# A change to a kernel

A Trainium2 kernel in Tile for eight cores. Each change is traced through the code before it is run; then its result is given, and at the end why.

## The inputs

From the reference program:

~~~python
kernel_name = 'mk_conv_preact_d1_conv_nhwc128_34a615'
_drawn_inputs = setup_float32
def setup_float32(seed: int = 0):
    np.random.seed(seed)
    _w = jnp.asarray
    def _rec_inputs():
        import jax
        import jax.numpy as jnp
        _gk = jax.random.key(0)
        x = -1.904e-05 + 0.9999 * jax.random.normal(jax.random.fold_in(_gk, 1), (8, 200, 288, 128), jnp.float32)
        return x
    x = _rec_inputs()
    def _L0_conv_setup():
        import jax, jax.numpy as jnp
        import numpy as np
        B, N, L, D, K = (8, 200, 288, 128, 128)
        key = jax.random.key(0)
        ks = jax.random.split(key, 6)
        s = 1.0 / np.sqrt(D)
        return {'X': jax.random.normal(ks[0], (B, N, L, D), dtype=jnp.float32), 'pattern': jax.random.normal(ks[1], (K, D), dtype=jnp.float32), 'Wq': jax.random.normal(ks[2], (D, D), dtype=jnp.float32) * s, 'bq': jax.random.normal(ks[3], (D,), dtype=jnp.float32) * s, 'Wk': jax.random.normal(ks[4], (D, D), dtype=jnp.float32) * s, 'bk': jax.random.normal(ks[5], (D,), dtype=jnp.float32) * s}
    _L0_conv_all = _L0_conv_setup()
    _L0_conv_in = {k: v for k, v in _L0_conv_all.items() if k in ('pattern', 'Wq', 'bq', 'Wk', 'bk', )}
    del _L0_conv_all
    return {
        "x": x,
        "L0_conv_pattern": _L0_conv_in["pattern"],
        "L0_conv_Wq": _L0_conv_in["Wq"],
        "L0_conv_bq": _L0_conv_in["bq"],
        "L0_conv_Wk": _L0_conv_in["Wk"],
        "L0_conv_bk": _L0_conv_in["bk"],
    }
def setup_float32(seed=0):
    import zlib
    import numpy as np
    out = dict(_drawn_inputs(seed))
    spreads = {}
    factors = {'L0_conv_bq': 4.64, 'L0_conv_bk': 8.0}
    for name, (base, spread) in spreads.items():
        noise = np.random.default_rng([zlib.crc32(name.encode()), seed]).standard_normal(out[name].shape)
        drawn = base * np.exp(spread * noise) if base else spread * noise
        out[name] = jnp.asarray(drawn.astype(out[name].dtype))
    for name, factor in factors.items():
        out[name] = (out[name] * factor).astype(out[name].dtype)
    return out
def setup_inputs():
    return {k: jnp.asarray(v).astype(jnp.bfloat16) for k, v in setup_float32(0).items()}
~~~

## The kernel

This version passes the check below.

~~~python
import concourse.bass as bass
from concourse import mybir
from concourse.masks import make_identity
from concourse.libnrt import (
    PhysicalAddress,
    get_dma_mask_from_physical,
    logical_to_physical_core_id,
)
BF = mybir.dt.bfloat16
F32 = mybir.dt.float32
ACTF = mybir.ActivationFunctionType
ALU = mybir.AluOpType
AX = mybir.AxisListType
CORES = 8
ALL = [list(range(CORES))]
B, TOK, D, K = 8, 57600, 128, 128
LOC = TOK // CORES
NT = LOC // 128
MAIN = CORES * NT * 128
NG = 32
EPS = 1e-5
CH = [8] * 7
NOSYNC = mybir.DependencyInfo(mybir.DependencyClass.NoSync, mybir.DependencyReason.DATA)
SYNC = mybir.DependencyInfo(mybir.DependencyClass.Sync, mybir.DependencyReason.DATA)
def input_shard_spec():
    return {}
def _route(arm, to_rank):
    rank = arm.logical % CORES
    dst = logical_to_physical_core_id(arm.logical - rank + to_rank, arm.node_id_4, trn_type="TRN2")
    pa = PhysicalAddress.from_phys(dst, node_id=arm.node_id_4)
    return dict(
        pid=pa.pnc,
        routing_id=pa.rid,
        dma_engine_mask=get_dma_mask_from_physical(arm.pa.phys, dst),
    )
def _lanes_from(arm, to_rank):
    return bin(_route(arm, to_rank)["dma_engine_mask"]).count("1")
def _lanes_into(arm, from_rank):
    rank = arm.logical % CORES
    src = logical_to_physical_core_id(arm.logical - rank + from_rank, arm.node_id_4, trn_type="TRN2")
    return bin(get_dma_mask_from_physical(src, arm.pa.phys)).count("1")
def kernel(tc, ins, outs):
    nc = tc.nc
    out = outs[0].rearrange("b h w d -> b (h w) d")
    xin = ins["x"].rearrange("b h w d -> b (h w) d")
    pid = nc.sync.partition_id()
    is0 = pid == 0
    not0 = pid != 0
    is1 = pid == 1
    base = nc.sync.snap(pid * (NT * 128))
    from contextlib import ExitStack
    with ExitStack() as es:
        const = es.enter_context(tc.sbuf_pool(name="const", bufs=1))
        xpool = es.enter_context(tc.sbuf_pool(name="xpool", bufs=5))
        spool = es.enter_context(tc.sbuf_pool(name="spool", bufs=3))
        work = es.enter_context(tc.sbuf_pool(name="work", bufs=4))
        lpool = es.enter_context(tc.sbuf_pool(name="land", bufs=5))
        small = es.enter_context(tc.sbuf_pool(name="small", bufs=2))
        ps1 = es.enter_context(tc.psum_pool(name="ps1", bufs=1))
        ps2 = es.enter_context(tc.psum_pool(name="ps2", bufs=2))
        class InOrder:
            def __init__(self, engine):
                self.engine = engine
            def __getattr__(self, name):
                verb = getattr(self.engine, name)
                return lambda *args, **kwargs: tc.keep_in_program_order(verb(*args, **kwargs))
        PE, ACT, DVE = InOrder(nc.tensor), InOrder(nc.scalar), InOrder(nc.vector)
        misc = ps1.tile([128, 512], F32, name="misc")
        nmp_of = [misc[:, 64 * (i + 1) : 64 * (i + 2)].bitcast(BF) for i in range(2)]
        z_of = [misc[:, 8 * i : 8 * i + 4] for i in range(2)]
        gms = ps1.tile([128, 512], F32, name="gm")
        gm_of = [gms[:, 256 * i : 256 * i + 129] for i in range(2)]
        pr, px = misc[:, 256 : 256 + 2 * NG], misc[:, 384:386]
        with tc.collective(replica_groups=ALL, shared_outs=[], sems=24, stream="ring") as cc:
            cc.wait_entry_barrier(synchronizes=[])
        x_tiles, stats, gathered, sums, mines = {}, {}, {}, {}, {}
        pushes = []
        def load(s, t0, t1, step, after=None):
            if t0 == 0:
                x_tiles[s] = xpool.tile([128, NT, D], BF, name="x")
            src = xin[s, bass.ds(base, NT * 128), :].rearrange("(p t) d -> p t d", p=128)
            for q in range(t0, t1, step):
                t = slice(q, min(q + step, t1))
                one = nc.sync.dma_start(out=x_tiles[s][:, t], in_=src[:, t])
                if after is not None:
                    tc.add_manual_dep(one.ins, after.ins.name, SYNC, reason="load order")
        def load_piece(s, p):
            if p == 0:
                x_tiles[s] = xpool.tile([128, NT, D], BF, name="x")
            t = slice(8 * p, 8 * p + 8)
            src = xin[s, bass.ds(base, NT * 128), :].rearrange("(p t) d -> p t d", p=128)
            nc.sync.dma_start(out=x_tiles[s][:, t], in_=src[:, t], cond=not0)
            stage = spool.tile([128, 8, D], BF, name="stage")
            src0 = xin[s, 0 : NT * 128, :].rearrange("(p t) d -> p t d", p=128)
            nc.sync.dma_start(out=stage[:], in_=src0[:, t], cond=is1)
            pushes.append((x_tiles[s][:, t], stage))
        nc.scalar.preload_act_table_set("natural_log_exp_and_others")
        xl = const.tile([128, 2, D], BF, name="xl")
        nc.sync.dma_start(
            out=xl[:], in_=xin[bass.ds(pid, 1), MAIN:TOK, :].rearrange("s (p t) d -> p (s t) d", p=128)
        )
        load(0, 0, 48, 16)
        load(0, 48, NT, 8)
        wq = const.tile([128, 128], BF, name="wq")
        wk = const.tile([128, 128], BF, name="wk")
        pat = const.tile([128, 128], BF, name="pat")
        bqb = const.tile([128, 1], BF, name="bqb")
        bkb = const.tile([128, 1], BF, name="bkb")
        nc.scalar.dma_start(out=wk[:], in_=ins["L0_conv_Wk"][:, :])
        nc.scalar.dma_start(out=pat[:], in_=ins["L0_conv_pattern"][:, :])
        nc.scalar.dma_start(out=wq[:], in_=ins["L0_conv_Wq"][:, :])
        nc.scalar.dma_start(out=bqb[:], in_=ins["L0_conv_bq"][:].rearrange("(d o) -> d o", o=1))
        nc.scalar.dma_start(out=bkb[:], in_=ins["L0_conv_bk"][:].rearrange("(d o) -> d o", o=1))
        load(1, 0, 35, 14)
        ones = const.tile([128, 128], BF, name="ones")
        DVE.memset(ones[:], 1.0)
        ident = const.tile([128, 128], BF, name="ident")
        make_identity(nc, ident[:])
        ident32 = const.tile([128, 128], F32, name="ident32")
        DVE.tensor_copy(out=ident32[:], in_=ident[:])
        signs = const.tile([CORES, 2], F32, name="signs")
        DVE.memset(signs[:, 0:1], -1.0)
        DVE.memset(signs[:, 1:2], 1.0)
        eps = const.tile([128, 1], F32, name="eps")
        DVE.memset(eps[:], EPS)
        gmat = const.tile([128, NG], F32, name="gmat")
        DVE.tensor_reduce(
            out=gmat[:], in_=ident32[:].rearrange("p (g c) -> p g c", c=4), axis=AX.X, op=ALU.add
        )
        DVE.tensor_scalar(gmat[:], gmat[:], 1.0 / (TOK * 4), None, op0=ALU.mult)
        own = const.tile([128, B], F32, name="own")
        DVE.memset(own[:], 0.0)
        vpid = nc.vector.partition_id()
        DVE.memset(own[:, bass.ds(vpid, 1)], 1.0)
        stl = const.tile([128, 2], F32, name="stl")
        DVE.memset(stl[:], 0.0)
        sel = const.tile([128, 4, 128], BF, name="sel")
        nmx = []
        for i in range(3):
            t = const.tile([128, 128], BF, name=f"nmx{i}")
            DVE.memset(t[:], 0.0)
            nmx.append(t)
        def square(gm, tile, start, stop):
            PE.matmul(gm[:, 0:128], lhsT=tile, rhs=tile, start=start, stop=stop, skip_group_check=True)
            PE.matmul(gm[:, 128:129], lhsT=tile, rhs=ones[:, 0:1], start=False, stop=stop, skip_group_check=True)
        def gram(s, t0, t1):
            for j in range(t0, t1):
                square(gm_of[s % 2], x_tiles[s][:, j, :], j == 0, j == NT - 1)
        def sums_in(gm):
            v = small.tile([128, 2], F32, name="v")
            dg = small.tile([128, 128], F32, name="dg")
            DVE.tensor_copy(out=v[:, 0:1], in_=gm[:, 128:129])
            DVE.tensor_tensor(out=dg[:], in0=gm[:, 0:128], in1=ident32[:], op=ALU.mult)
            DVE.tensor_reduce(out=v[:, 1:2], in_=dg[:], axis=AX.X, op=ALU.add)
            return v
        def by_group(v):
            for c in range(2):
                PE.matmul(pr[0:1, c * NG : (c + 1) * NG], lhsT=v[:, c : c + 1], rhs=gmat[:], start=True, stop=True)
        def sums_out(s):
            by_group(sums.pop(s))
            mine = small.tile([1, 2 * D], F32, name="mine")
            sums[-1] = DVE.scalar_tensor_tensor(
                out=mine[:].rearrange("p (g c) -> p g c", c=4),
                in0=lmine[:].unsqueeze(2).to_broadcast([1, 2 * NG, 4]),
                scalar=own[0:1, s : s + 1],
                in1=pr[0:1, 0 : 2 * NG].unsqueeze(2).to_broadcast([1, 2 * NG, 4]),
                op0=ALU.mult,
                op1=ALU.add,
            )
            mines[s] = mine
        def share(s, behind=False):
            every = small.tile([CORES, 2 * D], F32, name="every")
            past = [i for i in nc.cur_bb.bb.instructions if i.engine == mybir.EngineType.Pool][-1]
            with tc.collective(replica_groups=ALL, shared_outs=[every[:]], sems=1, stream="stats") as cc:
                if behind:
                    tc.add_manual_dep(cc.barrier_signals[0], past.name, NOSYNC, reason="behind the sends")
                inc = cc.remote_dma_broadcast_einops(
                    every[:], mines.pop(s)[:], remote_sem=cc.sems[0], repeat="R p f -> S (R p) f"
                )
                cc.wait_inc(cc.sems[0], inc, acquire=[every[:]])
                gathered[s] = every
                return cc.last_trigger
        def finish_stats(s):
            every = gathered.pop(s)
            for c in range(2):
                PE.matmul(px[:, c : c + 1], lhsT=every[:, c * D : (c + 1) * D], rhs=signs[:, c : c + 1], start=True, stop=True)
            yield
            st = const.tile([128, 2], F32, name=f"st{s}")
            m = small.tile([128, 2], F32, name="m")
            var = small.tile([128, 1], F32, name="var")
            DVE.tensor_copy(out=m[:], in_=px)
            DVE.scalar_tensor_tensor(
                out=var[:], in0=m[:, 0:1], scalar=m[:, 0:1], in1=m[:, 1:2], op0=ALU.mult, op1=ALU.subtract
            )
            DVE.tensor_scalar(var[:], var[:], -1.0, 0.0, op0=ALU.mult, op1=ALU.max)
            ACT.activation(out=var[:], in_=var[:], func=ACTF.Ln, bias=eps[:, 0:1])
            ACT.activation(out=st[:, 0:1], in_=var[:], func=ACTF.Exp, scale=-0.5)
            ACT.activation(out=st[:, 1:2], in_=st[:, 0:1], func=ACTF.Identity, scale=m[:, 0:1])
            stats[s] = st
            yield
            DVE.scalar_tensor_tensor(
                out=stl[:], in0=st[:], scalar=own[:, s : s + 1], in1=stl[:], op0=ALU.mult, op1=ALU.add
            )
        pcount = [0]
        def stage_transpose(g):
            n, x = g["n"], g["x"]
            xT = ps1.tile([128, 4, 128], BF, name="xT")
            for i in range(n):
                PE.transpose(xT[:, i, :], x[:, g["j0"] + i, :], ident[:])
            g["xT"] = xT
        def stage_norm(g):
            n, xT, st = g["n"], g["xT"], g["st"]()
            g["xh"] = xh = work.tile([128, 4, 128], BF, name="xh")
            ACT.activation(out=xh[:, 0:n], in_=xT[:, 0:n], func=ACTF.Identity, bias=st[:, 1:2], scale=st[:, 0:1])
        def stage_max(g):
            n, xh = g["n"], g["xh"]
            L = ps2.tile([128, 4, 128], F32, name="L")
            PE.matmul(
                L[:, 0:n], lhsT=ones[:], rhs=c2[:, 0 : n * 128], start=True, stop=False, skip_group_check=True
            )
            for i in range(n):
                PE.matmul(
                    L[:, i], lhsT=xh[:, i], rhs=a0[:], start=False, stop=i == n - 1, skip_group_check=True
                )
            nm = nmx[g["idx"] % 3]
            DVE.tensor_reduce(out=nm[:, 0:n], in_=L[:, 0:n], axis=AX.X, op=ALU.max, negate=True)
        def stage_exp(g, work_between):
            n, xh, nm = g["n"], g["xh"], nmx[g["idx"] % 3]
            nmp = nmp_of[g["idx"] % 2]
            PE.transpose(nmp, nm[:], ident[:])
            nmT = work.tile([128, 128], BF, name="nmT")
            ACT.copy(out=nmT[:], in_=nmp)
            LT = ps1.tile([128, 4, 128], F32, name="LT")
            PE.matmul(LT[:, 0:n], lhsT=a0[:], rhs=xh[:, 0:n], start=True, stop=False, skip_group_check=True)
            work_between()
            for i in range(n):
                PE.matmul(
                    LT[:, i], lhsT=sel[:, i, :], rhs=nmT[:], start=False, stop=i == n - 1, skip_group_check=True
                )
            g["wT"] = wT = work.tile([128, 4, 128], BF, name="wT")
            ACT.activation(out=wT[:, 0:n], in_=LT[:, 0:n], func=ACTF.Exp, bias=c0[:, 0:1])
        def stage_out(g):
            n, wT, x, res = g["n"], g["wT"], g["x"], g["res"]
            O = ps2.tile([128, 4, 128], F32, name="O")
            Z = z_of[g["idx"] % 2]
            for i in range(n):
                PE.matmul(O[:, i], lhsT=wT[:, i], rhs=pat[:], start=True, stop=True)
                PE.matmul(Z[:, i : i + 1], lhsT=wT[:, i], rhs=ones[:, 0:1], start=True, stop=True)
            rz = work.tile([128, 4], F32, name="rz")
            DVE.reciprocal(out=rz[:, 0:n], in_=Z[:, 0:n])
            for i in range(n):
                DVE.scalar_tensor_tensor(
                    out=res[:, g["r0"] + i], in0=O[:, i], scalar=rz[:, i : i + 1], in1=x[:, g["j0"] + i],
                    op0=ALU.mult, op1=ALU.add,
                )
        def send(res, n, store, push=False, last=False):
            land = lpool.tile([128, CORES - 1, n, 128], BF, name="land")
            shared = [land[:]]
            if push:
                xn, stage = pushes.pop(0)
                shared.append(xn)
            stream = pcount[0] % 3
            pcount[0] += 1
            with tc.collective(
                replica_groups=ALL, shared_outs=shared, sems=3 if push else 2, stream=stream, alternate_barrier_sems=True,
            ) as cc:
                for arm in tc.SwitchCoreId([mybir.EngineType.Pool]):
                    rank = arm.logical % CORES
                    if rank == 0:
                        got = [land[:]]
                        cc.wait_entry_barrier(synchronizes=[land[:]])
                        total = 16 * (CORES - 1)
                        if push:
                            total += _lanes_into(arm, 1)
                            got.append(xn)
                        cc.wait_inc(cc.sems[0], total, acquire=got)
                    else:
                        arrive, sent = cc.sems[0:2]
                        route, lanes = _route(arm, 0), _lanes_from(arm, 0)
                        parts = 16 // lanes
                        for q in range(parts):
                            t = slice(q * n // parts, (q + 1) * n // parts)
                            cc.remote_dma(land[:, rank - 1, t], res[:, t], remote_sem=arrive, local_sem=sent, **route)
                        cc.wait_inc(sent, 16, acquire_for_writing=[res[:, 0:n]], block_collective=last)
                        if rank == 1 and push:
                            cc.remote_dma(xn, stage[:], remote_sem=arrive, local_sem=cc.sems[2], **route)
                            cc.wait_inc(cc.sems[2], lanes, acquire_for_writing=[stage[:]], block_collective=last)
            store(res, land)
        def store_main(s, t0, n):
            view = out[s, 0:MAIN, :].rearrange("(r p t) d -> p r t d", r=CORES, p=128)
            def go(res, land):
                nc.sync.dma_start(out=view[:, 0, t0 : t0 + n, :], in_=res[:, 0:n], cond=is0, cond_hint=True)
                nc.sync.dma_start(out=view[:, 1:CORES, t0 : t0 + n, :], in_=land[:], cond=is0, cond_hint=True)
            return go
        def store_left(res, land):
            tail = out[:, MAIN:TOK, :].rearrange("s (p t) d -> p s t d", p=128)
            nc.sync.dma_start(out=tail[:, 0], in_=res[:, 0:2], cond=is0, cond_hint=True)
            nc.sync.dma_start(out=tail[:, 1:CORES], in_=land[:], cond=is0, cond_hint=True)
        def warm(n):
            t = ps2.tile([128, 4, 128], F32, name="O")
            for i in range(n):
                PE.matmul(t[:, 0], lhsT=ones[:], rhs=ones[:], start=True, stop=True)
        warm(34)
        wkT = const.tile([128, 128], F32, name="wkT")
        patT = const.tile([128, 128], F32, name="patT")
        wq32 = const.tile([128, 128], F32, name="wq32")
        pkT = const.tile([128, 128], F32, name="pkT")
        a0 = const.tile([128, 128], BF, name="a0")
        bq32 = const.tile([128, 128], F32, name="bq32")
        bk32 = const.tile([128, 1], F32, name="bk32")
        c0 = const.tile([128, 1], F32, name="c0")
        c2 = const.tile([128, 512], BF, name="c2")
        isq = 1.0 / float(D) ** 0.5
        tp = ps1.tile([128, 4, 128], BF, name="xT")
        for i, (src, dst) in enumerate(((wk, wkT), (pat, patT))):
            PE.transpose(tp[:, i, :], src[:], ident[:])
            DVE.tensor_copy(out=dst[:], in_=tp[:, i, :])
        DVE.tensor_copy(out=bk32[:], in_=bkb[:])
        warm(6)
        gml = ps1.tile([128, 4, 128], F32, name="LT")[:].rearrange("p t k -> p (t k)")
        for t in range(2):
            square(gml, xl[:, t, :], t == 0, t == 1)
        warm(4)
        pk = ps2.tile([128, 4, 128], F32, name="L")
        PE.matmul(pk[:, 0, :], lhsT=wkT[:], rhs=patT[:], start=True, stop=True)
        DVE.tensor_scalar(pkT[:], pk[:, 0, :], bk32[:, 0:1], isq, op0=ALU.add, op1=ALU.mult)
        DVE.tensor_copy(out=wq32[:], in_=wq[:])
        DVE.tensor_copy(out=bq32[:], in_=bqb[:, 0:1].to_broadcast([128, 128]))
        vl = sums_in(gml)
        gram(0, 0, 10)
        pa0 = ps2.tile([128, 4, 128], F32, name="L")
        PE.matmul(pa0[:, 0, :], lhsT=wq32[:], rhs=pkT[:], start=True, stop=True)
        DVE.tensor_copy(out=a0[:], in_=pa0[:, 0, :])
        pc0 = ps2.tile([128, 4, 128], F32, name="L")
        PE.matmul(pc0[:, 0, :], lhsT=pkT[:], rhs=bq32[:], start=True, stop=True)
        DVE.tensor_copy(out=c0[:], in_=pc0[:, 0, 0:1])
        pc2 = ps2.tile([128, 4, 128], F32, name="O")
        PE.matmul(pc2[:, 0, :], lhsT=bq32[:], rhs=pkT[:], start=True, stop=True)
        by_group(vl)
        lmine = const.tile([1, 2 * NG], F32, name="lmine")
        DVE.tensor_copy(out=lmine[:], in_=pr[0:1, 0 : 2 * NG])
        chi = const.tile([128, 128], BF, name="chi")
        clo = const.tile([128, 128], F32, name="clo")
        crow = const.tile([128, 128], F32, name="crow")
        DVE.tensor_copy(out=chi[:], in_=pc2[:, 0, :])
        DVE.tensor_tensor(out=clo[:], in0=pc2[:, 0, :], in1=chi[:], op=ALU.subtract)
        DVE.tensor_scalar(clo[:], clo[:], ident32[:, 1:2], None, op0=ALU.mult)
        DVE.scalar_tensor_tensor(
            out=crow[:], in0=chi[:], scalar=ident32[:, 0:1], in1=clo[:], op0=ALU.mult, op1=ALU.add
        )
        DVE.tensor_copy(
            out=c2[:].rearrange("p (r k) -> p r k", r=4), in_=crow[:].unsqueeze(1).to_broadcast([128, 4, 128])
        )
        for i in range(4):
            DVE.tensor_copy(out=sel[:, i, :], in_=ident[:, i : i + 1].to_broadcast([128, 128]))
        gram(0, 10, NT)
        sums[0] = sums_in(gm_of[0])
        sums_out(0)
        share(0)
        trigger = sums.pop(-1)
        load(1, 35, NT, 11, after=trigger)
        load(2, 0, 32, 16, after=trigger)
        groups = []
        first = []
        for s in range(B):
            t0 = 0
            first.append(len(groups))
            sizes = [8] * 7
            if s == 0:
                sizes = [2, 2, 4, 4, 4] + [8] * 5
            if s == B - 1:
                sizes = [8] * 6 + [4, 4]
            for k, n in enumerate(sizes):
                if s == B - 1 and k == 1:
                    groups.append(dict(x=xl, st=lambda: stl, j0=0, n=2, r0=0, send=dict(n=2, store=store_left)))
                for g in range(0, n, 4):
                    groups.append(dict(s=s, st=lambda s=s: stats[s], j0=t0 + g, n=min(4, n - g), r0=g))
                groups[-1]["send"] = dict(n=n, store=store_main(s, t0, n))
                t0 += n
        pieces = [(4 + p, 2, 4 + p) for p in range(3)]
        pieces += [(8 + 2 * p, 3 + p // 7, p % 7) for p in range(35)]
        rides = [i + 2 for i, _, _ in pieces]
        for i, g in enumerate(groups):
            g["idx"] = i
            if "send" in g:
                g["send"]["last"] = i >= len(groups) - 17
                if "s" in g and rides and i + 3 >= rides[0]:
                    g["send"]["push"] = True
                    rides.pop(0)
        assert not rides
        def fill():
            yield
            yield
            done = None
            for s in range(2, B):
                of = 13
                for q in range(of):
                    if done is not None:
                        sums_out(done)
                        done = None
                    gram(s, NT * q // of, NT * (q + 1) // of)
                    if q == of - 1:
                        sums[s] = sums_in(gm_of[s % 2])
                        done = s
                    yield
            sums_out(done)
        filler = fill()
        def advance(stage, i, work_between=lambda: next(filler, None)):
            if not 0 <= i < len(groups):
                return
            g = groups[i]
            if stage == 0:
                if "s" in g:
                    g["x"] = x_tiles[g["s"]]
                stage_transpose(g)
            elif stage == 1:
                stage_max(g)
            elif stage == 2:
                stage_exp(g, work_between)
            else:
                if g["r0"] == 0:
                    g["res"] = work.tile([128, 8, 128], BF, name="res")
                else:
                    g["res"] = groups[i - 1]["res"]
                stage_out(g)
                if "send" in g:
                    send(g["res"], **g["send"])
        def norm(i):
            if 0 <= i < len(groups):
                stage_norm(groups[i])
        advance(0, 0)
        gram(1, 0, 12)
        warm(12)
        steps = finish_stats(0)
        next(steps)
        next(steps)
        norm(0)
        gram(1, 12, 28)
        warm(8)
        advance(1, 0)
        advance(0, 1)
        norm(1)
        gram(1, 28, 35)
        advance(2, 0, lambda: gram(1, 35, 40))
        advance(1, 1)
        advance(0, 2)
        norm(2)
        gram(1, 40, 45)
        advance(3, 0)
        advance(2, 1, lambda: gram(1, 45, 50))
        advance(1, 2)
        advance(0, 3)
        norm(3)
        gram(1, 50, NT)
        sums[1] = sums_in(gm_of[1])
        advance(3, 1)
        for _ in steps:
            pass
        for i in range(4, len(groups) + 3):
            for at, s, p in pieces:
                if i == at:
                    load_piece(s, p)
            advance(0, i)
            norm(i)
            advance(1, i - 1)
            advance(2, i - 2)
            if i == 4:
                sums_out(1)
            if i > 4:
                advance(3, i - 3)
            if i == 6:
                share(1, behind=True)
            for s in range(2, B):
                if i == 19 + 13 * (s - 2):
                    share(s, behind=True)
            for s in range(1, B):
                if i == first[s] - 4:
                    steps = finish_stats(s)
                if first[s] - 4 <= i <= first[s] - 2:
                    next(steps, None)
~~~

## The check

Each version is built for the chip and then run in the instruction-level simulator with its race detector on. The run must end, and the outputs must be finite and agree with the reference within bounds. A version can fail by a data race, a semaphore race, a deadlock, NaN or inf, wrong values, a read of memory that it has not written, or a refusal by the build. The simulator fills memory that was never written with NaN and refuses most reads of bytes that still belong to an earlier tile. Tile gives a tile its slot at its first write; tiles of one tag take their slots in the order in which the code first writes them, while other ready work may be reordered; a deadlock over slots is found when the kernel is built. The race detector takes semaphore waits and drains, with what follows from them, as order. Queue order serves between TensorE's matmuls and transposes, except in the row-tile case below; on another engine it does not order a compute instruction's write after an earlier compute instruction's read, whatever the distance. It also counts as data races, when nothing orders them, two engines on one PSUM bank and 32-partition quadrant, reads included; two matmuls from different row tiles of one tiling mode into one bank and quadrant; and two Pool instructions in which different Q7 cores both read or both write the same 16 partitions, the cores being counted from each operand's start partition. A wait on an engine's compute instruction covers its earlier compute instructions. Most reads of SBUF or PSUM bytes last written under another tensor's name are refused, padding included.

## Change 1, to the kernel above

~~~diff
--- before.py
+++ after.py
@@ -300,7 +300,7 @@
             t = ps2.tile([128, 4, 128], F32, name="O")
             for i in range(n):
                 PE.matmul(t[:, 0], lhsT=ones[:], rhs=ones[:], start=True, stop=True)
-        warm(34)
+        warm(28)
         wkT = const.tile([128, 128], F32, name="wkT")
         patT = const.tile([128, 128], F32, name="patT")
         wq32 = const.tile([128, 128], F32, name="wq32")
@@ -327,6 +327,7 @@
         DVE.tensor_copy(out=wq32[:], in_=wq[:])
         DVE.tensor_copy(out=bq32[:], in_=bqb[:, 0:1].to_broadcast([128, 128]))
         vl = sums_in(gml)
+        warm(16)
         gram(0, 0, 10)
         pa0 = ps2.tile([128, 4, 128], F32, name="L")
         PE.matmul(pa0[:, 0, :], lhsT=wq32[:], rhs=pkT[:], start=True, stop=True)
@@ -377,8 +378,8 @@
                     groups.append(dict(s=s, st=lambda s=s: stats[s], j0=t0 + g, n=min(4, n - g), r0=g))
                 groups[-1]["send"] = dict(n=n, store=store_main(s, t0, n))
                 t0 += n
-        pieces = [(4 + p, 2, 4 + p) for p in range(3)]
-        pieces += [(8 + 2 * p, 3 + p // 7, p % 7) for p in range(35)]
+        pieces = [(5 + p, 2, 4 + p) for p in range(3)]
+        pieces += [(9 + 2 * p, 3 + p // 7, p % 7) for p in range(35)]
         rides = [i + 2 for i, _, _ in pieces]
         for i, g in enumerate(groups):
             g["idx"] = i
@@ -389,11 +390,9 @@
                     rides.pop(0)
         assert not rides
         def fill():
-            yield
-            yield
             done = None
             for s in range(2, B):
-                of = 13
+                of = 13 if s == 2 else 14
                 for q in range(of):
                     if done is not None:
                         sums_out(done)
@@ -441,22 +440,15 @@
         advance(0, 1)
         norm(1)
         gram(1, 28, 35)
-        advance(2, 0, lambda: gram(1, 35, 40))
-        advance(1, 1)
-        advance(0, 2)
-        norm(2)
-        gram(1, 40, 45)
-        advance(3, 0)
-        advance(2, 1, lambda: gram(1, 45, 50))
-        advance(1, 2)
-        advance(0, 3)
-        norm(3)
-        gram(1, 50, NT)
+        for k in range(3):
+            advance(2, k, lambda: advance(1, k + 1))
+            advance(0, k + 2)
+            norm(k + 2)
+            gram(1, 35 + 7 * k, 42 + 7 * k)
+            advance(3, k)
+            next(steps, None)
         sums[1] = sums_in(gm_of[1])
-        advance(3, 1)
-        for _ in steps:
-            pass
-        for i in range(4, len(groups) + 3):
+        for i in range(5, len(groups) + 3):
             for at, s, p in pieces:
                 if i == at:
                     load_piece(s, p)
@@ -464,14 +456,14 @@
             norm(i)
             advance(1, i - 1)
             advance(2, i - 2)
-            if i == 4:
+            if i == 5:
                 sums_out(1)
-            if i > 4:
+            if i > 5:
                 advance(3, i - 3)
             if i == 6:
                 share(1, behind=True)
             for s in range(2, B):
-                if i == 19 + 13 * (s - 2):
+                if i == 19 + 14 * (s - 2):
                     share(s, behind=True)
             for s in range(1, B):
                 if i == first[s] - 4:
~~~

### Trace

1. Hunks in order.
 - `warm(34)` becomes `warm(28)`: fewer matmuls into one `O` tile (ps2).
 - A new `warm(16)` after `vl = sums_in(gml)`: one more `O` tile.
 - `pieces` moves one trip later: touches `xpool`, `spool` and `rides`, hence which sends push.
 - `fill()` loses two bare yields, and `of` is 13 for s=2, else 14: touches the `gms` bank and `sums`.
 - The hand-written start becomes a `for k in range(3)`, with `stage_max` inside `stage_exp`: touches `L`, `LT`, `xT`, `nmx`, misc, `xh`, `res`.
 - The main loop starts at 5; `sums_out(1)` goes to 5, and `share(s)` to 19+14(s-2).

2. The warm calls. `t = ps2.tile(..., name="O")` is written by PE and never read. The tiles of tag `O` in order are warm(28), warm(6), warm(4), warm(16), `pc2`, and later warm(12) and warm(8). There are two slots. The new tile's only accessors are its own matmuls, so its slot frees by itself. `pc2` is read by DVE for `chi` and `clo` before warm(12) and warm(8) are written in later code, and slot release covers those reads. `ones` is memset earlier. PSUM stays at misc, gm, xT, LT plus 2 L and 2 O, which is 8 banks.

3. Stage coverage. Before the k loop: stage 0 of groups 0 and 1, norm 0 and 1, stage 1 of group 0.
 - k=0: exp(0) with max(1) inside, transpose 2, norm 2, out(0).
 - k=1: exp(1) with max(2), transpose 3, norm 3, out(1).
 - k=2: exp(2) with max(3), transpose 4, norm 4, out(2).
 - Trip 5: transpose 5, norm 5, max(4), exp(3); `if i > 5` skips out(2), already done. Trip 6: out(3).
 Each stage of each group runs once. The lambda captures `k` but is called at once inside `stage_exp`, so its value is current.

4. Does max inside exp break an open PSUM accumulation? `LT[:, 0:n]` starts in the LT bank, and max then issues `start=True` in an `L` bank. The Trainium skill's PSUM page states that `first_mm` clears only its own bank in the quadrants it writes, so the later `sel` matmuls still add into LT. `xh(k+1)` comes from norm(k+1), issued earlier. exp(0) reads `nmx[0]` while max(1) writes `nmx[1]`; max(3) writes `nmx[0]` after exp(0)'s transpose, and Tile tracks that write after read. `xh` has 4 slots, with at most three live.

5. Could the in-order engines cycle? For k=0 PE runs: transpose nmp(0), LT start, the L(1) matmuls, LT adds waiting for ACT's `nmT`, transpose 2. ACT runs: nmT copy, Exp(0), norm(2). DVE runs: reduce L(1), then out(0). L(1)'s slot was last held by setup tiles or max tiles whose DVE reads come earlier. `xT(2)` needs norm(1), earlier on ACT. Each wait points backward in code, so no cycle closes.

6. The `gms` bank holds both `gm_of[0]` and `gm_of[1]`, so a `start` at j==0 clears the other half's bits. Is gram(1) closed before gram(2) opens? Ranges for s=1: 0-12, 12-28, 28-35, then 35-42, 42-49, 49-56. It ends before trip 5, and `sums[1] = sums_in(gm_of[1])` follows it. gram(2) first runs through `advance(2, 3)` on trip 5. The filler never interleaves two values of s. The bits are safe, and the DVE read against later PE writes of this one tile is tracked.

7. Filler timing. s=2 takes 13 quanta, trips 5 to 17; `sums_out(2)` runs on trip 18 and share(2) on trip 19. s=3 takes 14, trips 18 to 31; out on 32, share on 33. In general out is at 18+14(s-2) and share one later. For s=7 the quanta are trips 74 to 87, out on 88, share on 89. `finish_stats(s)` starts at `first[s]-4` = 25+14(s-2), six trips after share. For s=1: `sums_out(1)` at 5, share at 6, finish at 11. Every `mines.pop(s)` and `gathered.pop(s)` finds its key. `sums[1]`'s `v` has two slots and no intervening sums_in.

8. `steps` for s=0: two `next` calls precede the loop, and the third, on k=0, does the `stl` update and ends the generator; further calls return None. `stats[0]` was set by the second call, before norm(0). `stl` later reaches group 101; its last update is trip 97.

9. Pushes. Sends sit at groups 0-4, then every even group to 100. `rides` is 7, 8, 9, 11, 13, ... The rule `i + 3 >= rides[0]` gives group 4 (trip 7), 6 (trip 9), 8 (11), 10 (13), and so on to group 78 (trip 81). All 38 are placed, so the assert holds. Matching loads run at 5, 6, 7, 9, 11, ..., 77, each before its push, so `pushes.pop(0)` never meets an empty list.

10. Does core 0 receive x before reading it? s=2: token 32 is first read by q=7 (30-34) on trip 12, received on trip 7; token 40 on trip 14, received on 9; token 48 on trip 16, received on 11. s=3: piece p is read on trip 18+2p and received on 13+2p. Each later s adds 14 to both, so the lead stays five trips. Reads thus follow `cc.wait_inc(cc.sems[0], total, acquire=got)` in code. On other cores the load is earlier still.

11. The `stage` slots are tighter: load at T, push at T+4 in the steady state. At trip 13's load the live tiles are those loaded at 9 (pushed at the end of 13), 11 and the new one: three of three. The one loaded at 7 was pushed on trip 11. At trip 9: the tile of trip 5 went on 7, leaving 6, 7 and 9. Question: does a load wait for a push written after it? No; each needed release is at least two trips back. The sync queue can stall there, but the awaited push needs only work earlier in the code, such as the stores that free `land`, so it does not close a ring.

12. `xpool`: x(5) is first written on trip 37 and reuses x(0), last read by out(14) on trip 17; x(6) on 51 against trip 31; x(7) on 65 against 45. No shortage. `res` and `land` keep their sends in the same order.

13. Collectives. Group 3 no longer pushes and group 78 does, so that send declares 2 semaphores and the other 3. `total` and the senders' calls test the same `push` flag on every core. The `last` sends start at index 98, beyond any push. The inside of `tc.collective` is not printed.

14. Weighing. No certain fault appears. The riskiest new access is the third `stage` slot, closed by the push two trips earlier; next is max inside an open LT, closed by separate banks. A small doubt remains over cross-core progress with the tighter slots. The forecast is a pass.

Verdict before the run: it passes the check (chance of passing: 86 in 100).

### Result

The version passed the check.

## Why change 1 passed

A near version read memory that it had not written, or went out of bounds:

~~~text
concourse.bass_interp.WorkerFailure: Worker process crashed during simulation: 1 (exit code 1)
Worker 1 raised RuntimeError: Attempt to read data for sbuf tensor x_49992 (id: 436) accessed memory that's potentially conflicting with
- x_420 (line 80, id: 45)
~~~

From that version to this one:

~~~diff
--- before.py
+++ after.py
@@ -393,5 +393,5 @@
             done = None
             for s in range(2, B):
-                of = 13
+                of = 13 if s == 2 else 14
                 for q in range(of):
                     if done is not None:
@@ -464,5 +464,5 @@
                 share(1, behind=True)
             for s in range(2, B):
-                if i == 19 + 13 * (s - 2):
+                if i == 19 + 14 * (s - 2):
                     share(s, behind=True)
             for s in range(1, B):
~~~

The weakest place is core 0's copy of x. The loads of x in `load_piece` carry `cond=not0`, so on core 0 those pieces arrive only when core 1 pushes them, and a `gram` is held only by a `cc.wait_inc(..., acquire=got)` that stands earlier in the code. Within a trip the filler in `advance(2, i - 2)` runs before the send in `advance(3, i - 3)`.

Pushes of one image span 14 trips, two per piece. With `of = 13` everywhere, the gram gains a trip per image. For s=7 it starts on trip 70, while pieces arrive at 69, 71, 73 and so on. Quantum 3, on trip 73, reads tokens 12 to 16. Token 16 is in the piece pushed later on trip 73, so nothing holds that read. For s=6 the corresponding read is on trip 60, after arrival on 59.

`of = 13 if s == 2 else 14` keeps pace with the pushes: s=7 starts on 74 and reads token 16 on 78. The `19 + 14 * (s - 2)` line moves the shares accordingly.

The message fits x(7) in the slot of x(2): with five slots x(7) follows x(2), only s=7 reads ahead of its push, and `load(2, 0, 32, 16)` had written token 16 there under the older name. The message gives generated names, with line 80 for the older tile, and it does not say which core Worker 1 held. The rule on earlier tiles' bytes is the check's. The old kernel also used 13, but started s=7 on 71 and pushed two trips sooner.

On a chip. No chip run of this version is shown, and a pass in the simulator leaves that open.

The trace in hindsight. Step 10 decided it, with the trip numbers of step 7: the lead of push over read stays five trips for s=3 and later. Recounted for s=7, the first piece arrives on trip 69 and is read on 74. The trace did not ask what 13 quanta would have done with the moved pushes, which is the near version's fault. The pass settles the open doubt of steps 11 and 14 about progress with three `stage` slots, in the simulator only. Step 13 left the inside of `tc.collective` unprinted; the settled meaning of `acquire=` supports step 10, since reads later in the code wait for the count and earlier ones do not.

To carry over. When the trips of cross-core pushes and of the compute that reads them are retimed, recount arrival against first read for the last image, including the order inside one trip, because a drift of one trip per image can show only there.
